# A change to a kernel

A Trainium2 kernel in raw Bass. Each change is traced through the code before it is run; then its result is given, and at the end why.

## The inputs

The reference program's inputs, by name, type and shape:

~~~text
x: float32 [64, 64, 288]
cond_1152: float32 [64, 288]
L0_cond_w_qkv: float32 [288, 864]
L0_cond_b_qkv: float32 [864]
L0_cond_w_proj: float32 [288, 288]
L0_cond_b_proj: float32 [288]
L0_cond_w_fc1: float32 [288, 1152]
L0_cond_b_fc1: float32 [1152]
L0_cond_w_fc2: float32 [1152, 288]
L0_cond_b_fc2: float32 [288]
L0_cond_w_ada: float32 [288, 1728]
L0_cond_b_ada: float32 [1728]
L1_cond_w_adaln: float32 [288, 1728]
L1_cond_b_adaln: float32 [1728]
L1_cond_w_qkv: float32 [288, 864]
L1_cond_b_qkv: float32 [864]
L1_cond_w_proj: float32 [288, 288]
L1_cond_b_proj: float32 [288]
L1_cond_w_gate: float32 [288, 4]
L1_cond_w1: float32 [4, 288, 1152]
L1_cond_b1: float32 [4, 1152]
L1_cond_w2: float32 [4, 1152, 288]
L1_cond_b2: float32 [4, 288]
~~~

## The kernel

This version passes the check below. Parts that the changes do not touch are left out, as marked.

~~~python
import concourse.bass as bass
from concourse import mybir
from contextlib import ExitStack
F32 = mybir.dt.float32
F32R = mybir.dt.float32r
I32 = mybir.dt.int32
ALU = mybir.AluOpType
ACT = mybir.ActivationFunctionType
AX = mybir.AxisListType
P = 128
NSEQ, SEQ, D = 64, 64, 288
HEADS = 16
HD = D // HEADS
HID = 4 * D
EXPERTS = 4
TOKENS = NSEQ * SEQ
TILES = TOKENS // P
BLK = 2 * P
NB = TOKENS // BLK
MCH = HID // P
EPS = 1e-6
LAYERS = 2
TAIL = D - 2 * P
MB = 4 * P
MLP_BLOCKS = (TOKENS // MB, 2 * TOKENS // MB + EXPERTS - 1)
# ... lines 26 to 39 stand in the diff
ST_LN1, ST_QK, ST_SCORE, ST_PV, ST_PROJ, ST_LN2, ST_GATE, ST_ROUTE = range(8)
DEPTH = (ST_LN2, ST_ROUTE)
# ... lines 42 to 47 left out
def build(nc, x, cond, w_qkv, b_qkv, w_proj, b_proj, w_up, b_up, w_down, b_down, w_ada, b_ada,
          w_gate, out):
    ctx = ExitStack()
    with ctx:
        def sb(name, shape, dt=F32):
            return ctx.enter_context(nc.sbuf_tensor(name, shape, dt))
        def sem(name):
            return ctx.enter_context(nc.semaphore(name))
        X = sb("X", [P, TILES, D])
        hs = [sb(f"hs{i}", [P, 5, MB], F32R) for i in range(2)]
# ... lines 58 to 61 left out
        gate_bc = sb("gate_bc", [P, 4, D])
        moda_bc = sb("moda_bc", [P, 2, 2 * D])
        modf_bc = sb("modf_bc", [P, 2, 2 * D])
# ... lines 65 to 71 stand in the diff
        bup = [sb(f"bup{i}", [P, MCH]) for i in range(2)]
        wg = sb("wg", [P, 3, EXPERTS])
# ... lines 74 to 77 left out
        rowmax = [sb(f"rowmax{t}", [P, HEADS]) for t in range(2)]
        rden = [sb(f"rden{t}", [P, HEADS]) for t in range(2)]
        earlier = sb("earlier", [P, P])
# ... lines 81 to 92 left out
        place = sb("place", [P, 4, EXPERTS])
# ... lines 94 to 102 left out
        more = sb("more", [P, EXPERTS, 7])
# ... lines 104 to 124 left out
        class Region:
            def __init__(self, at):
                self.at = at
            def take(self, name, shape, dt=F32):
                n = 4
                for k in shape[1:]:
                    n *= k
                t = nc.alloc_sbuf_tensor_at(name, shape, dt, offset=self.at)
                self.at += (n + 31) // 32 * 32
                assert self.at <= top, (name, self.at, top)
                return t
        ctx.enter_context(nc.sbuf_tensor("fence", [P, (top - base) // 4 - 32], F32))
# ... lines 137 to 141 left out
        upraw = [Region(up_at[i]).take(f"up{i}_raw", [P, 5, HID]) for i in range(2)]
        dnraw = [Region(dn_at[i]).take(f"dn{i}_raw", [P, DN_COLS]) for i in range(2)]
# ... lines 144 to 146 left out
        def dn_lo(i, m0, m1):
            return dn[i][:, DLO + m0 * D:DLO + m1 * D]
# ... lines 149 to 161 stand in the diff
        prob = [r.take(f"prob{t}", [P, HEADS, SEQ]) for t in range(2)]
        probT = [r.take(f"probT{t}", [P, 8 * P]) for t in range(2)]
        blank = r.take("blank", [P, 4, PAYLOAD])
        assert r.at <= dn_at[1] + DN_BYTES
        r = Region(rest_at)
        xh = r.take("xh", [P, 2, D])
# ... lines 168 to 206 left out
        scores = ctx.enter_context(nc.psum_tensor("scores", [P, 1024], F32))
        probT_ps = ctx.enter_context(nc.psum_tensor("probT_ps", [P, 1024], F32))
        gemm = [ctx.enter_context(nc.psum_tensor(f"gemm{i}", [P, 512], F32)) for i in range(2)]
        tbank = [ctx.enter_context(nc.psum_tensor(f"tbank{i}", [P, 512], F32)) for i in range(2)]
# ... lines 211 to 215 left out
        small_in = [sem(f"small_in{l}") for l in range(LAYERS)]
        bias_in, bup_out = map(sem, ("bias_in", "bup_out"))
        gates_out = [sem(f"gates_out{l}") for l in range(LAYERS)]
        wada_in = [sem(f"wada_in{l}") for l in range(LAYERS)]
        w1_in, wdn_in, out_done = map(sem, ("w1_in", "wdn_in", "out_done"))
        gate_in = [sem(f"gate_in{i}") for i in range(2)]
        moda_in, modf_in, blo_in = map(sem, ("moda_in", "modf_in", "blo_in"))
        rows_out = [sem(f"rows_out{i}") for i in range(4)]
        put = [sem(f"put{i}") for i in range(4)]
        blank_done, blank_out, total_out = map(sem, ("blank_done", "blank_out", "total_out"))
        const_done, silu_done, silu_mm, silu_sb = map(sem, ("const_done", "silu_done", "silu_mm", "silu_sb"))
        ada_mm, ada_sb, ada_one = map(sem, ("ada_mm", "ada_sb", "ada_one"))
        w_hi, w_lo, wd_hi, wd_lo, w2_done, bv_done, bv_mm, bp_done, vbd_init = map(sem, (
            "w_hi", "w_lo", "wd_hi", "wd_lo", "w2_done", "bv_done", "bv_mm", "bp_done", "vbd_init"))
        ln_stats, ln_mv, ln_ve, ln_rstd = (
# ... lines 231 to 239 stand in the diff
            "ot_mm", "os_hi", "os_lo", "os_one", "pj_mm", "y_gate", "x_attn"))
        lg_mm, lg_sb, route, chosen, px_mm, px_sb, pos_done, table_step, table_done = map(sem, (
            "lg_mm", "lg_sb", "route", "chosen", "px_mm", "px_sb", "pos_done", "table_step", "table_done"))
        def seven(pe, dst, stationary, moving, w_first, tail=3 * TAIL):
            for n, (ws, xs, rows) in enumerate(PAIRS[:-1] + [(4, 4, tail)]):
                a, b = (ws, xs) if w_first else (xs, ws)
                mm = pe.matmul(dst, stationary(a, rows), moving(b, rows),
                               start=(n == 0), stop=(n == len(PAIRS) - 1))
            return mm
# ... lines 249 to 266 left out
        def split_w1_hi(act, ph, c):
# ... lines 268 to 270 left out
            act.activation(w[:, 0:2, cs], upraw[1 - ph][:, 2:4, cs], ACT.Copy).then_inc(w_hi, 1)
            act.activation(w[0:3 * TAIL, 4, cs], wrawC[0:3 * TAIL, cs], ACT.Copy).then_inc(w_hi, 1)
        def split_w1_lo(dve, ph, c):
# ... lines 274 to 280 left out
            low = w[2 * TAIL:3 * TAIL, 4, cs]
            dve.tensor_tensor(low, wrawC[2 * TAIL:3 * TAIL, cs], low.bitcast(F32), ALU.subtract).then_inc(w_lo, 1)
# ... lines 283 to 299 stand in the diff
            eng.dma_start(bproj_bc[l][:, :], b_proj[l].unsqueeze(0).to_broadcast([P, D])).then_inc(small_in[l], 16)
            if l:
                eng.dma_start(wg[:, 0:2, :], w_gate[0:2 * P, :].rearrange("(s p) n -> p s n", p=P)).then_inc(small_in[l], 16)
                eng.dma_start(wg[0:TAIL, 2, :], w_gate[2 * P:D, :]).then_inc(small_in[l], 16)
        def load_bup(sp):
            sp.dma_start(bup_first[:, :], b_up[0].rearrange("(m p) -> p m", p=P),
                         allow_slow_non_contiguous=True).then_inc(bias_in, 16)
            for e in range(EXPERTS):
                sp.dma_start(bup_all[:, e, :], b_up[1 + e].rearrange("(m p) -> p m", p=P),
                             allow_slow_non_contiguous=True).then_inc(bias_in, 16)
# ... lines 310 to 327 left out
        def ada_product(pe, l, j):
            if j == 0:
                pe.wait_ge(wada_in[l], 48)
            for k, rows in enumerate((P, P, TAIL)):
                mm = pe.matmul(ada_ps[l][j][0:NSEQ, 0:NADA], scT[0:rows, k, :], wada[l][0:rows, k, j * NADA:(j + 1) * NADA],
# ... lines 333 to 345 left out
        with nc.Block() as block:
            @block.sync
            def _(sp):
# ... lines 349 to 359 left out
            def _(pool):
# ... lines 361 to 399 left out
            def _(act):
# ... lines 401 to 407 left out
            def _(pe):
                pe.wait_ge(const_done, 4)
                pe.wait_ge(silu_done, 1)
                for s, (c0, c1) in enumerate(((0, P), (P, 2 * P), (2 * P, D))):
                    mm = pe.transpose(scores[0:c1 - c0, s * NSEQ:(s + 1) * NSEQ], scond[:, c0:c1], ident[0:NSEQ, 0:NSEQ])
# ... lines 413 to 418 left out
            def _(dve):
                dve.wait_ge(silu_mm, 1)
                dve.tensor_copy(scT[:, 0:2, :], scores[:, 0:2 * NSEQ].rearrange("p (s b) -> p s b", s=2))
                dve.tensor_copy(scT[0:TAIL, 2, :], scores[0:TAIL, 2 * NSEQ:3 * NSEQ]).then_inc(silu_sb, 1)
                for l in range(LAYERS):
# ... lines 424 to 427 left out
                    ada_scale(dve, l)
# ... lines 429 to 434 stand in the diff
        def gate_load(sp, l, b):
            for half in range(2):
                sp.dma_start(gate_bc[half * SEQ:(half + 1) * SEQ, 2 * (b % 2):2 * (b % 2) + 2, :],
                             by_half(gate_a[l], 2 * b, 2, half)).then_inc(gate_in[b % 2], 16)
        def mod_load(sp, dst, table, b, done):
            for half in range(2):
                sp.dma_start(dst[half * SEQ:(half + 1) * SEQ, :, :], by_half(table, 2 * b, 2, half)).then_inc(done, 16)
# ... lines 442 to 445 left out
        def attention(l):
# ... lines 447 to 452 left out
            def at(s, k):
                return s - k if 0 <= s - k < NB else None
# ... lines 455 to 457 left out
            def placed(s):
                return routed(s - 1)
# ... lines 460 to 467 left out
            with nc.Block() as block:
                @block.sync
                def _(sp):
# ... lines 471 to 475 left out
                    if l == 0:
                        load_small(sp, 1)
                        load_bup(sp)
# ... lines 479 to 489 stand in the diff
                                sp.dma_start(rows1[n * MB:(n + 1) * MB, :].rearrange("(t p) c -> p t c", p=P),
# ... lines 491 to 494 left out
                        if s == 2:
                            sp.wait_ge(bp_done, 3 * l + 3)
                            sp.dma_start(w5[3 * TAIL + 1:PROJ_TAIL, 4, 3 * D:HID].bitcast(F32),
                                         bproj_lo[3 * TAIL:3 * TAIL + 1, :].bitcast(F32)).then_inc(blo_in, 16)
# ... lines 499 to 506 left out
                        if s == NB + ST_SCORE - 1:
                            sp.wait_ge(s_mm, 4 * L + 4 * NB)
# ... lines 509 to 512 left out
                        if s == NB + ST_PV - 1:
                            sp.wait_ge(pv_mm, 2 * L + 2 * NB)
                            if l == 0:
                                load_w1C(sp, 1)
# ... lines 517 to 530 stand in the diff
                            if b + 2 < NB:
                                gate_load(sp, l, b + 2)
                            if l:
                                sp.wait_ge(x_attn, 2 * L + 2 * b + 2)
                                sp.dma_start(total[b * BLK:(b + 1) * BLK, :].rearrange("(t p) c -> p t c", p=P),
                                             X[:, 2 * b:2 * b + 2, :]).then_inc(total_out, 16)
                        b = at(s, ST_LN1)
# ... lines 538 to 541 left out
                    if l == 0:
                        b = NB - 1
                        sp.wait_ge(ln_h, 2 * NB)
                        sp.dma_start(rows0[b * BLK:(b + 1) * BLK, :].rearrange("(t p) c -> p t c", p=P),
                                     htok[:, row_slots(b), H0:PAYLOAD]).then_inc(rows_out[b % 4], 16)
                        sp.wait_ge(blank_out, 16 * (SLOT_BLOCKS + 1))
# ... lines 548 to 554 stand in the diff
                        pool.memset(blank[:, :, :], 0.0).then_inc(blank_done, 1)
                        pool.wait_ge(blank_done, 1)
# ... lines 557 to 573 left out
                    def body(s):
# ... lines 575 to 583 left out
                        if b is not None:
                            for t in range(2):
                                pool.wait_ge(y_gate, 2 * L + 2 * b + t + 1)
                                pool.tensor_tensor(X[:, 2 * b + t, :], X[:, 2 * b + t, :], y[:, t, :], ALU.add).then_inc(x_attn, 1)
                        b = at(s, ST_LN2)
                        if b is not None:
                            if l:
                                pool.tensor_copy(htok[:, row_slots(b), EXPERTS:H0], ids[:, 2 * b:2 * b + 2, :]).then_inc(ids_done, 1)
                    steps(body)
# ... lines 593 to 602 stand in the diff
                    act.wait_ge(vbd_init, 6 * (l + 1))
                    def high(dst, bank, t, done):
                        ts = slice(t * P, (t + 1) * P)
                        act.activation(dst[:, 0:2, ts], bank[:, 0:2 * P].rearrange("p (s k) -> p s k", s=2), ACT.Copy).then_inc(done, 1)
                        act.activation(dst[0:TAIL, 4, ts], bank[0:TAIL, 2 * P:3 * P], ACT.Copy).then_inc(done, 1)
                        act.activation(dst[2 * TAIL:3 * TAIL, 4, ts], bank[0:TAIL, 2 * P:3 * P], ACT.Copy).then_inc(done, 1)
                    def attn_high(s, t):
                        b = at(s, ST_PROJ)
                        if b is not None:
                            ge(act, pj_mm, 2 * L + 2 * (b - 1) + t + 1)
                            act.wait_ge(ot_mm, 2 * L + 2 * b + t + 1)
                            high(os5, tbank[t], t, os_hi)
# ... lines 615 to 621 stand in the diff
                        b = at(s, ST_PV)
                        if b is not None:
                            ge(act, pv_mm, 2 * L + 2 * (b - 1) + t + 1)
                            for c in range(2):
                                act.wait_ge(pt_mm, 4 * L + 4 * b + 2 * t + c + 1)
                                act.activation(probT[t][:, c * 512:(c + 1) * 512], probT_ps[:, c * 512:(c + 1) * 512],
                                               ACT.Copy).then_inc(pt_sb, 1)
                    def exps(s, t):
                        b = at(s, ST_SCORE)
                        if b is not None:
                            act.wait_ge(s_sub, 4 * L + 4 * b + 2 * t + 2)
                            act.activation(prob[t][:, :, :], prob[t][:, :, :], ACT.Exp, scale=float(HD) ** -0.5).then_inc(s_exp, 1)
                    def body(s):
                        attn_high(s, 0)
                        probs(s, 0)
# ... lines 637 to 644 stand in the diff
                                ge(act, lg_mm, 2 * (b - 1) + t + 1)
                                act.wait_ge(ht_mm, 2 * b + t + 1)
                                bank = probT_ps[:, 512 * t:512 * t + 3 * P]
                                act.activation(hT[t][:, 0:2, :].rearrange("p s k -> p (s k)"), bank[:, 0:2 * P], ACT.Copy).then_inc(ht_sb, 1)
                                act.activation(hT[t][0:TAIL, 2, :], bank[0:TAIL, 2 * P:3 * P], ACT.Copy).then_inc(ht_sb, 1)
                        b = at(s, ST_QK)
                        if b is not None:
                            i = b % 2
                            ge(act, pv_mm, 2 * L + 2 * (b - 2) + 2)
                            for t in range(2):
                                act.wait_ge(v_mm, 2 * L + 2 * b + t + 1)
                                vals = gemm[t][:, 0:D].rearrange("p (h o d) -> p h o d", o=2, d=HD)
                                for half in range(2):
                                    for odd in range(2):
                                        act.activation(
                                            vbd[i][odd * SEQ:(odd + 1) * SEQ, 2 * t + half, :, odd * VW:odd * VW + HD],
# ... lines 661 to 675 stand in the diff
                    steps(body, {} if l else {NB + ST_PROJ - 1: next_weights})
                @block.vector
                def _(dve):
                    def value_bias():
                        dve.wait_ge(small_in[l], 16 * SMALL + 32 * l)
                        dve.memset(onesr[:, :], 1.0).then_inc(bv_done, 1)
                        dve.wait_ge(bv_done, 4 * l + 1)
                        for s in range(3):
                            rows = P if s < 2 else 3 * TAIL
                            dve.tensor_scalar(bvB[0:rows, s, :], onesr[0:rows, :], bv[0:rows, l, s:s + 1], None, ALU.mult).then_inc(bv_done, 1)
# ... lines 686 to 710 left out
                    def softmax_shift(s, t, c):
                        b = at(s, ST_SCORE)
                        if b is None:
                            return
                        heads = slice(c * BANK_HEADS, (c + 1) * BANK_HEADS)
                        sc = scores[:, c * 512:(c + 1) * 512].rearrange("p (h k) -> p h k", k=SEQ)
                        dve.wait_ge(s_mm, 4 * L + 4 * b + 2 * t + c + 1)
                        dve.tensor_reduce(out=rowmax[t][:, heads], in_=sc, axis=AX.X, op=ALU.max).then_inc(s_max, 1)
                        dve.wait_ge(s_max, 4 * L + 4 * b + 2 * t + c + 1)
                        ge(dve, pt_mm, 4 * L + 4 * (b - 1) + 2 * t + c + 1)
                        dve.tensor_tensor(prob[t][:, heads, :], sc,
                                          rowmax[t][:, heads].unsqueeze(2).to_broadcast([P, BANK_HEADS, SEQ]),
                                          ALU.subtract).then_inc(s_sub, 1)
                    def ln_statistics(bs):
                        for k, b in bs.items():
                            for t in range(2):
                                if k:
                                    dve.wait_ge(x_attn, 2 * L + 2 * b + t + 1)
                                dve.bn_stats(out=stats[k][:, t, :], in_=X[:, 2 * b + t, :]).then_inc(ln_stats[k], 1)
                        for k, b in bs.items():
                            dve.wait_ge(ln_stats[k], 2 * L + 2 * b + 2)
                            for t in range(2):
                                dve.bn_aggr(out=meanvar[k][:, t, :], in_=stats[k][:, t, :]).then_inc(ln_mv[k], 1)
                        for k, b in bs.items():
                            dve.wait_ge(ln_mv[k], 2 * L + 2 * b + 2)
                            dve.tensor_scalar(vareps[k][:, :], meanvar[k][:, :, 1], EPS, None, ALU.add).then_inc(ln_ve[k], 1)
# ... lines 737 to 798 left out
                    def block_table():
# ... lines 800 to 819 left out
                        dve.scalar_tensor_tensor(out=table[:, 0, :], in0=eidx[:, :], scalar=float(TOKENS), in1=kidx[:, :],
                                                 op0=ALU.mult, op1=ALU.add).then_inc(table_done, 1)
                        dve.tensor_copy(table[:, 1, :], eidx[:, :]).then_inc(table_done, 1)
                        link2(dve.tensor_tensor(onehot[:, :, :], reached[:, :, 0:4], reached[:, :, 1:5], ALU.subtract))
                        dve.tensor_scalar(barred[:, :, :], onehot[:, :, :], -3.0e38, None, ALU.mult).then_inc(table_done, 1)
                    def body(s):
                        attn_low(s, 0)
                        softmax_shift(s, 0, 0)
# ... lines 828 to 836 stand in the diff
                                dve.wait_ge(gates_out[0], 64)
                                dve.wait_ge(gates_out[1], 64)
                            for t in range(2):
                                dve.wait_ge(pv_mm, 2 * L + 2 * b + t + 1)
                                res = tbank[t][:, 0:HEADS * VW].rearrange("p (h d) -> p h d", d=VW)
                                dve.reciprocal(rden[t][:, :], res[:, :, HD]).then_inc(o_rec, 1)
                                dve.wait_ge(o_rec, 2 * L + 2 * b + t + 1)
# ... lines 844 to 864 stand in the diff
                            ln2(norms[1])
                        b = at(s, ST_GATE)
# ... lines 867 to 874 left out
                            dve.wait_ge(x_rest, 48)
                    def next_weights(c):
# ... lines 877 to 882 stand in the diff
                        for c in range(2):
                            after[NB + ST_PROJ - 1 + c] = next_weights(c)
                    steps(body, after)
                    if l == 0:
# ... lines 887 to 894 stand in the diff
                            mm = pe.matmul(tbank[0][:, 0:D], bvB[0:rows, s, :], w5[0:rows, ws, 3 * D:HID].bitcast(F32),
                                           start=(n == 0), stop=(n == 4))
                        mm.then_inc(bv_mm, 1)
                    def proj_bias_read():
                        pe.wait_ge(bp_done, 3 * l + 3)
                    def transposes(row, bank):
                        for k in range(2):
                            pe.transpose(bank[:, k * P:(k + 1) * P], row[:, k * P:(k + 1) * P], ident[:, :])
                        return pe.transpose(bank[0:TAIL, 2 * P:3 * P], row[:, 2 * P:D], ident[:, :])
                    def score(s, t):
# ... lines 905 to 924 stand in the diff
                            return
                        pe.wait_ge(s_exp, 2 * L + 2 * b + t + 1)
                        pairs = prob[t][:, :, :].rearrange("p h k -> p (h k)")
                        for c in range(2):
                            ge(pe, pt_sb, 4 * L + 4 * b + 2 * t + c - 1)
# ... lines 930 to 933 left out
                            for q in range(4):
                                n = 4 * c + q
                                mm = pe.transpose(probT_ps[:, n * P:(n + 1) * P], pairs[:, n * P:(n + 1) * P], ident[:, :])
                            mm.then_inc(pt_mm, 1)
                    def prefixes(s, q):
                        i = q % 2
                        pe.wait_ge(chosen, q + 1)
                        b = at(s, ST_SCORE)
                        if b is not None:
                            pe.wait_ge(s_sub, 4 * L + 4 * b + 4)
                        ge(pe, px_sb, q)
                        mm = pe.matmul(prefix_ps, earlier[:, :], sel[i][:, :, :].rearrange("p t e -> p (t e)"), start=True, stop=False)
                        by_tile = prefix_ps.rearrange("p (t e) -> p t e", e=EXPERTS)
                        for t in range(3):
                            n = 3 - t
                            mm = pe.matmul(by_tile[:, t + 1:, :], ones[:, :], sel[i][:, t, :].unsqueeze(1).to_broadcast([P, n, EXPERTS]),
                                           start=False, stop=(q == 0 and t == 2))
                        if q:
                            mm = pe.matmul(by_tile, ones[:, :], acc[1 - i][:, :].unsqueeze(1).to_broadcast([P, 4, EXPERTS]),
                                           start=False, stop=True)
                        if q == NB // 2 - 1:
# ... lines 955 to 980 stand in the diff
                            pe.wait_ge(v_sb, 8 * L + 8 * b + 8)
                            for t in range(2):
                                pe.wait_ge(pt_sb, 4 * L + 4 * b + 2 * t + 2)
                                ge(pe, os_lo, 4 * L + 4 * (b - 1) + 2 * t + 2)
                                for n in range(HEADS // 2):
                                    for half in range(2):
                                        mm = pe.matmul(tbank[t][half * SEQ:(half + 1) * SEQ, n * 2 * VW:(n + 1) * 2 * VW],
# ... lines 988 to 993 stand in the diff
                                pe.wait_ge(ln_h, 2 * L + 2 * b + t + 1)
                                if at(s, ST_PV) is not None:
                                    pe.wait_ge(pt_sb, 4 * L + 4 * at(s, ST_PV) + 4)
                                ge(pe, lg_sb, 2 * (b - 1) + t + 1)
                                transposes(row_tile(b, t)[:, H0:PAYLOAD], probT_ps[:, 512 * t:512 * t + 3 * P]).then_inc(ht_mm, 1)
                        b = at(s, ST_QK)
                        if b is not None:
                            for t in range(2):
                                ts = slice(t * P, (t + 1) * P)
# ... lines 1003 to 1010 stand in the diff
                                ts = slice(t * P, (t + 1) * P)
# ... lines 1012 to 1014 left out
                                if b + 1 < NB:
                                    pe.wait_ge(o_norm, 2 * L + 2 * (b + 1) + t + 1)
                                seven(pe, tbank[t][:, 0:D], lambda s, r: os5[0:r, s, ts],
                                      lambda s, r: w5[0:r, s, 3 * D:HID], False, PROJ_TAIL).then_inc(pj_mm, 1)
# ... lines 1019 to 1023 left out
                        if l and b is not None:
                            for t in range(2):
                                pe.wait_ge(ht_sb, 4 * b + 2 * t + 2)
# ... lines 1027 to 1035 stand in the diff
                            for t in range(2):
                                pe.wait_ge(o_norm, 2 * L + 2 * b + t + 1)
                                ge(pe, y_gate, 2 * L + 2 * (b - 1) + t + 1)
                                transposes(o[t], tbank[t]).then_inc(ot_mm, 1)
                        b = at(s, ST_LN1)
                        if b is not None:
# ... lines 1042 to 1048 stand in the diff
        f2_mm = [sem(f"f2_mm{l}") for l in range(LAYERS)]
        gelu_sb = [sem(f"gelu_sb{l}") for l in range(LAYERS)]
        g_hi = [sem(f"g_hi{l}") for l in range(LAYERS)]
        g_lo = [sem(f"g_lo{l}") for l in range(LAYERS)]
        z_bias = [sem(f"z_bias{l}") for l in range(LAYERS)]
        z_gate = [sem(f"z_gate{l}") for l in range(LAYERS)]
        rt_mm = [sem(f"rt_mm{l}") for l in range(LAYERS)]
        m_hi = [sem(f"m_hi{l}") for l in range(LAYERS)]
        m_lo = [sem(f"m_lo{l}") for l in range(LAYERS)]
        rows_in = [[sem(f"rows_in{l}{i}") for i in range(2)] for l in range(LAYERS)]
        zgate_in, x_mlp = map(sem, ("zgate_in", "x_mlp"))
# ... lines 1060 to 1086 left out
        def mlp(l):
# ... lines 1088 to 1094 left out
            with nc.Block() as block:
                @block.sync
                def _(sp):
# ... lines 1098 to 1109 left out
                    def load_half(p, h):
                        c0, c1 = h * HID // 2, (h + 1) * HID // 2
                        if p >= 2:
                            sp.wait_ge(p_out[p % 2][h], half_out(p - 2, h))
                        if is_up(p):
                            e = p // 2
                            parts = ((w_up[1 + e], c0, c1, c0),) if e < EXPERTS else (
# ... lines 1117 to 1199 left out
                def _(pool):
# ... lines 1201 to 1233 left out
                def _(act):
# ... lines 1235 to 1258 left out
                    for n in range(N):
# ... lines 1260 to 1264 left out
                        bias = bup[b % 2] if l else bup_first
# ... lines 1266 to 1273 left out
                def _(dve):
# ... lines 1275 to 1377 left out
                def _(pe):
                    def rows_T(b, k):
# ... lines 1380 to 1387 left out
                        for t in range(4):
                            row = htok[:, 4 * i + t, H0:]
                            n = P if k < 2 else TAIL
                            mm = pe.transpose(bank[0:n, t * P:(t + 1) * P], row[:, k * P:k * P + n], ident[:, :])
# ... lines 1392 to 1402 left out
                    def rows_down(n):
# ... lines 1404 to 1410 left out
                        for t in range(4):
# ... lines 1412 to 1414 left out
                            for q, (a, w) in enumerate(((gelu_hi, dn_hi), (gelu_hi, dn_lo), (gelu_lo, dn_hi))):
                                mm = pe.matmul(down_ps[t], a[n % 3][:, ts], w(i, m, m + 1),
# ... lines 1417 to 1475 left out
~~~

## The check

Each version is built for the chip and then run in the instruction-level simulator with its race detector on. The run must end, and the outputs must be finite and agree with the reference within bounds. A version can fail by a data race, a semaphore race, a deadlock, NaN or inf, wrong values, a read of memory that it has not written, or a refusal by the build. The simulator fills memory that was never written with NaN and refuses most reads of bytes that still belong to an earlier tile.

## Change 1, to the kernel above

~~~diff
--- before.py
+++ after.py
@@ -26,14 +26,12 @@
 SLOT_BLOCKS = EXPERTS * TOKENS // MB + 1
 H0 = EXPERTS + 2
 PAYLOAD = H0 + D
-GROUPS = [(0, 7), (7, 14), (14, 16)]
-KEYS2 = 64
-M2 = KEYS2 + (GROUPS[2][1] - GROUPS[2][0]) * HD
+HG = 4
+HROWS = P // HG
 K_, Q_ = 1, 0
-QK_ITEMS = [[(K_, 0, 0)], [(K_, 1, 0)], [(K_, 2, KEYS2), (Q_, 2, 0)], [(Q_, 0, 0)], [(Q_, 1, 0)]]
-QK_SB = [0, 1, 2, 4, 5, 6]
+QK_ITEMS = [(q, g) for g in range(HEADS // HG) for q in (K_, Q_)]
+NQK = len(QK_ITEMS)
 BANK_HEADS = 512 // SEQ
-SCORE_PARTS = [[(0, 0, 7), (1, 7, 8)], [(1, 8, 14), (2, 14, 16)]]
 PAIRS = [(0, 0, P), (1, 1, P), (0, 2, P), (1, 3, P), (2, 0, P), (3, 1, P), (4, 4, 3 * TAIL)]
 VW = HD + 1
 PROJ_TAIL = 3 * TAIL + 2
@@ -65,7 +63,7 @@
         bproj_lo = sb("bproj_lo", [P, D], F32R)
         y = sb("y", [P, 4, D])
         bproj_bc = [sb(f"bproj_bc{l}", [P, D]) for l in range(LAYERS)]
-        bqk = [sb(f"bqk{l}", [P, 6]) for l in range(LAYERS)]
+        bqk = [sb(f"bqk{l}", [P, 2 * HEADS // HG]) for l in range(LAYERS)]
         bv = sb("bv", [P, LAYERS, 3])
         bup_first = sb("bup_first", [P, MCH])
         bup_all = sb("bup_all", [P, EXPERTS, MCH])
@@ -149,13 +147,11 @@
         def dn_raw(i, m0, m1):
             return dnraw[i][:, DLO + m0 * D:DLO + m1 * D]
         r = Region(up_at[0])
-        kbd = r.take("kbd", [P, HEADS, BLK])
-        qT = [r.take(f"qT{i}", [P, 3, BLK]) for i in range(2)]
+        wqk = r.take("wqk", [P, 5, 2 * HEADS * HROWS], F32R)
         assert r.at <= up_at[0] + UP_BYTES
         r = Region(dn_at[0])
-        kT = r.take("kT", [P, 3, BLK])
+        qkT = [r.take(f"qkT{q}", [P, HEADS // HG, BLK]) for q in range(2)]
         vbd = [r.take(f"vbd{i}", [P, 4, HEADS // 2, 2 * VW]) for i in range(2)]
-        wqk2 = r.take("wqk2", [P, 5, M2], F32R)
         assert r.at <= dn_at[0] + DN_BYTES
         w5 = up[1]
         r = Region(dn_at[1])
@@ -231,9 +227,9 @@
             [sem(f"{n}{k}") for k in range(2)] for n in ("ln_stats", "ln_mv", "ln_ve", "ln_rstd"))
         ln_xc, ln_x, ln_T, ln_c, ln_h = map(sem, ("ln_xc", "ln_x", "ln_T", "ln_c", "ln_h"))
         h_hi, h_lo, ht_mm, ht_sb, ids_done = map(sem, ("h_hi", "h_lo", "ht_mm", "ht_sb", "ids_done"))
-        qk_mm, qk_sb, v_mm, v_sb, kbd_init, kbd_in = map(sem, (
-            "qk_mm", "qk_sb", "v_mm", "v_sb", "kbd_init", "kbd_in"))
-        s_mm, s_max, s_sub, s_exp = map(sem, ("s_mm", "s_max", "s_sub", "s_exp"))
+        qk_mm, qk_sb, v_mm, v_sb = map(sem, (
+            "qk_mm", "qk_sb", "v_mm", "v_sb"))
+        s_row, s_mm, s_max, s_sub, s_exp = map(sem, ("s_row", "s_mm", "s_max", "s_sub", "s_exp"))
         pt_mm, pt_sb, pv_mm, o_rec, o_norm = map(sem, (
             "pt_mm", "pt_sb", "pv_mm", "o_rec", "o_norm"))
         ot_mm, os_hi, os_lo, os_one, pj_mm, y_gate, x_attn = map(sem, (
@@ -283,17 +279,17 @@
         NADA = 6 * D // 4
         ada_ps = [[gemm[0], gemm[1], tbank[0], tbank[1]],
                   [probT_ps[:, 0:512], probT_ps[:, 512:1024], scores[:, 512:1024], scores[:, 0:512]]]
-        SMALL = 6 + 4 + 1
+        SMALL = 2 * HG + 4 + 1
         def load_ada(sp, l):
             sp.dma_start(wada[l][:, 0:2, :], w_ada[l][0:2 * P, :].rearrange("(s p) n -> p s n", p=P)).then_inc(wada_in[l], 16)
             sp.dma_start(wada[l][0:TAIL, 2, :], w_ada[l][2 * P:D, :]).then_inc(wada_in[l], 16)
             sp.dma_start(ada[l][:, :], b_ada[l].unsqueeze(0).to_broadcast([NSEQ, 6 * D])).then_inc(wada_in[l], 16)
         def load_small(eng, l):
-            for g, (h0, h1) in enumerate(GROUPS):
-                for q in range(2):
-                    p0 = KEYS2 if q == K_ and g == 2 else 0
-                    eng.dma_start(bqk[l][p0:p0 + (h1 - h0) * HD, 3 * q + g:3 * q + g + 1],
-                                  b_qkv[l][q * D + h0 * HD:q * D + h1 * HD].unsqueeze(1)).then_inc(small_in[l], 16)
+            for q in range(2):
+                src = bass.AP(b_qkv[l].tensor, b_qkv[l].offset + q * D, [[HG * HD, HG], [1, HROWS], [HD, HEADS // HG]])
+                for h in range(HG):
+                    eng.dma_start(bqk[l][h * HROWS:(h + 1) * HROWS, q * (HEADS // HG):(q + 1) * (HEADS // HG)],
+                                  src[h], allow_slow_non_contiguous=True).then_inc(small_in[l], 16)
             for s, p0, rows in ((0, 0, P), (1, 0, P), (2, 0, TAIL), (2, 2 * TAIL, TAIL)):
                 c0 = 2 * D + s * P
                 eng.dma_start(bv[p0:p0 + rows, l, s:s + 1], b_qkv[l][c0:c0 + rows].unsqueeze(1)).then_inc(small_in[l], 16)
@@ -429,6 +425,12 @@
         def ge(eng, s, value):
             if value > 0:
                 eng.wait_ge(s, value)
+        def head_columns(rows, part):
+            w = w5[0:rows, part, 0:2 * D].bitcast(F32)
+            for q in range(2):
+                dst = wqk[0:rows, part, q * HEADS * HROWS:(q + 1) * HEADS * HROWS]
+                yield (dst.rearrange("p (g h d) -> p h g d", h=HG, d=HROWS),
+                       bass.AP(w.tensor, w.offset + q * D, [list(w.ap[0]), [HG * HD, HG], [HD, HEADS // HG], [1, HROWS]]))
         def by_half(d, first_tile, tiles, half):
             src = d.rearrange("(t h) c -> h t c", h=2)[half, first_tile:first_tile + tiles, :]
             return src.unsqueeze(0).to_broadcast([SEQ, tiles, d.shape[1]])
@@ -479,11 +481,6 @@
                         sp.wait_ge(blank_done, 2)
                         sp.dma_start(total[TOKENS:TOKENS + MB, :].rearrange("(t p) c -> p t c", p=P),
                                      blank[:, :, H0:PAYLOAD]).then_inc(blank_out, 16)
-                    def key_blocks(g):
-                        h0, h1 = GROUPS[g]
-                        for h in range(h0, h1):
-                            rows = slice((h - h0) * HD, (h - h0 + 1) * HD)
-                            sp.dma_start(kbd[rows, h, :], kT[rows, g, :]).then_inc(kbd_in, 16)
                     def body(s):
                         if l == 0:
                             for n in range(2 * s, min(2 * s + 2, SLOT_BLOCKS)):
@@ -517,14 +514,6 @@
                                 load_wdn(sp)
                             else:
                                 load_slot_dn(sp, 0, 0)
-                        b = at(s, ST_QK)
-                        if b is not None:
-                            if b == 0:
-                                sp.wait_ge(kbd_init, l + 1)
-                            ge(sp, s_mm, 4 * L + 4 * b)
-                            for n in range(3):
-                                sp.wait_ge(qk_sb, 6 * L + 6 * b + n + 1)
-                                key_blocks(n)
                         b = at(s, ST_PROJ)
                         if b is not None:
                             sp.wait_ge(y_gate, 2 * L + 2 * b + 2)
@@ -548,7 +537,8 @@
                         sp.wait_ge(bup_out, 16)
                 @block.gpsimd
                 def _(pool):
-                    pool.memset(kbd[:, :, :], 0.0).then_inc(kbd_init, 1)
+                    for dst, src in head_columns(3 * TAIL, 4):
+                        pool.tensor_copy(dst, src).then_inc(w2_done, 1)
                     if l:
                         init_vbd(pool, l)
                     else:
@@ -593,10 +583,9 @@
                 @block.scalar
                 def _(act):
                     act.activation(warm[:, 0:1], mhalf[:, 0:1], ACT.Exp)
-                    c0 = GROUPS[2][0] * HD
-                    for part, rows in ((slice(0, 4), P), (slice(4, 5), 3 * TAIL)):
-                        act.activation(wqk2[0:rows, part, 0:KEYS2], w5[0:rows, part, c0:c0 + KEYS2].bitcast(F32), ACT.Copy).then_inc(w2_done, 1)
-                        act.activation(wqk2[0:rows, part, KEYS2:M2], w5[0:rows, part, D + c0:2 * D].bitcast(F32), ACT.Copy).then_inc(w2_done, 1)
+                    for part in range(2):
+                        for dst, src in head_columns(P, part):
+                            act.activation(dst, src, ACT.Copy).then_inc(w2_done, 1)
                     for t in range(2):
                         act.activation(os5[3 * TAIL:PROJ_TAIL, 4, t * P:(t + 1) * P], ones[3 * TAIL:PROJ_TAIL, :], ACT.Copy).then_inc(os_one, 1)
                     act.wait_ge(small_in[l], 16 * SMALL + 32 * l)
@@ -615,7 +604,7 @@
                     def norm_high(s, t):
                         b = at(s, ST_QK)
                         if b is not None:
-                            ge(act, qk_mm, 5 * L + 5 * (b - 1))
+                            ge(act, qk_mm, NQK * (L + b - 1))
                             act.wait_ge(ln_T, 2 * L + 2 * b + t + 1)
                             high(hs[b % 2], gemm[t], t, h_hi)
                     def probs(s, t):
@@ -637,8 +626,8 @@
                         attn_high(s, 1)
                         norm_high(s, 0)
                         probs(s, 1)
+                        norm_high(s, 1)
                         exps(s, 0)
-                        norm_high(s, 1)
                         b = at(s, ST_GATE)
                         if l and b is not None:
                             for t in range(2):
@@ -661,15 +650,11 @@
                                             vals[half * SEQ:(half + 1) * SEQ, :, odd, :], ACT.Copy).then_inc(v_sb, 1)
                         exps(s, 1)
                         if b is not None:
-                            ge(act, kbd_in, 256 * (L + b))
-                            ge(act, s_mm, 4 * L + 4 * (b - 2) + 4)
-                            for n, item in enumerate(QK_ITEMS):
-                                act.wait_ge(qk_mm, 5 * L + 5 * b + n + 1)
-                                for q, g, p0 in item:
-                                    M = (GROUPS[g][1] - GROUPS[g][0]) * HD
-                                    dst = (qT[i] if q == Q_ else kT)[0:M, g, :]
-                                    act.activation(dst, gemm[n % 2][p0:p0 + M, 0:BLK], ACT.Identity,
-                                                   bias=bqk[l][p0:p0 + M, 3 * q + g:3 * q + g + 1]).then_inc(qk_sb, 1)
+                            for n, (q, g) in enumerate(QK_ITEMS):
+                                col = q * (HEADS // HG) + g
+                                act.wait_ge(qk_mm, NQK * (L + b) + n + 1)
+                                act.activation(qkT[q][:, g, :], gemm[n % 2][:, 0:BLK], ACT.Identity,
+                                               bias=bqk[l][:, col:col + 1]).then_inc(qk_sb, 1)
                     def next_weights():
                         for c in range(SLICES):
                             split_w1_hi(act, 1, c)
@@ -828,9 +813,7 @@
                         softmax_shift(s, 0, 1)
                         attn_low(s, 1)
                         norm_low(s, 0)
-                        softmax_shift(s, 1, 0)
                         norm_low(s, 1)
-                        softmax_shift(s, 1, 1)
                         b = at(s, ST_PV)
                         if b is not None:
                             if l == 0 and b == 0:
@@ -844,21 +827,23 @@
                                 ge(dve, ot_mm, 2 * L + 2 * (b - 1) + t + 1)
                                 dve.tensor_tensor(o[t][:, :].rearrange("p (h d) -> p h d", d=HD), res[:, :, 0:HD],
                                                   rden[t][:, :].unsqueeze(2).to_broadcast([P, HEADS, HD]), ALU.mult).then_inc(o_norm, 1)
+                        softmax_shift(s, 1, 0)
+                        softmax_shift(s, 1, 1)
+                        norms = {k: at(s, st) for k, st in enumerate((ST_LN1, ST_LN2)) if at(s, st) is not None}
+                        if norms:
+                            ln_statistics(norms)
+                        b = at(s, ST_PROJ)
+                        if b is not None:
+                            dve.wait_ge(gate_in[b % 2], 32 * (NB // 2 * l + b // 2 + 1))
+                            for t in range(2):
+                                ge(dve, x_attn, 2 * L + 2 * (b - 1) + t + 1)
+                                dve.wait_ge(pj_mm, 2 * L + 2 * b + t + 1)
+                                dve.tensor_tensor(y[:, t, :], tbank[t][:, 0:D], gate_bc[:, 2 * (b % 2) + t, :], ALU.mult).then_inc(y_gate, 1)
                         q = placed(s)
                         if q is not None:
                             rows_of(q)
                             if q == NB // 2 - 1:
                                 block_table()
-                        norms = {k: at(s, st) for k, st in enumerate((ST_LN1, ST_LN2)) if at(s, st) is not None}
-                        if norms:
-                            ln_statistics(norms)
-                        b = at(s, ST_PROJ)
-                        if b is not None:
-                            dve.wait_ge(gate_in[b % 2], 32 * (NB // 2 * l + b // 2 + 1))
-                            for t in range(2):
-                                ge(dve, x_attn, 2 * L + 2 * (b - 1) + t + 1)
-                                dve.wait_ge(pj_mm, 2 * L + 2 * b + t + 1)
-                                dve.tensor_tensor(y[:, t, :], tbank[t][:, 0:D], gate_bc[:, 2 * (b % 2) + t, :], ALU.mult).then_inc(y_gate, 1)
                         if 0 in norms:
                             ln1(norms[0])
                         if 1 in norms:
@@ -877,6 +862,9 @@
                         return lambda: split_w1_lo(dve, 1, c)
                     if l == 0:
                         dve.wait_ge(x_first, 16)
+                    for part in range(2, 4):
+                        for dst, src in head_columns(P, part):
+                            dve.tensor_copy(dst, src).then_inc(w2_done, 1)
                     value_bias()
                     after = {1: proj_bias, 3: rest_of_x}
                     if l == 0:
@@ -887,8 +875,8 @@
                         split_w1_lo(dve, 1, 2)
                 @block.tensor
                 def _(pe):
-                    pe.wait_ge(w2_done, 4 * (l + 1))
                     pe.wait_ge(os_one, 2 * (l + 1))
+                    pe.wait_ge(w2_done, 10 * (l + 1))
                     def proj_bias():
                         pe.wait_ge(bv_done, 4 * l + 4)
                         for n, (s, ws, rows) in enumerate(((0, 0, P), (0, 2, P), (1, 1, P), (1, 3, P), (2, 4, 3 * TAIL))):
@@ -905,20 +893,23 @@
                         b = at(s, ST_SCORE)
                         if b is None:
                             return
-                        i = b % 2
-                        pe.wait_ge(kbd_in, 256 * (L + b + 1))
-                        pe.wait_ge(qk_sb, 6 * L + 6 * b + 6)
-                        for c, parts in enumerate(SCORE_PARTS):
-                            if t == 0 and c and placed(s - 1) is not None:
-                                pe.wait_ge(px_sb, placed(s - 1) + 1)
-                            ge(pe, s_sub, 4 * L + 4 * b + 2 * t + c - 1)
-                            for g, h0, h1 in parts:
-                                M = (GROUPS[g][1] - GROUPS[g][0]) * HD
+                        pe.wait_ge(qk_sb, NQK * (L + b + 1))
+                        for n, (c, part) in enumerate(((0, 0), (1, 0), (0, 1), (1, 1))):
+                            place = 2 * c + part
+                            if part:
+                                pe.wait_ge(s_row, 4 * L + 4 * b + 2 * t + c + 1)
+                            else:
+                                if t == 0 and c and placed(s - 1) is not None:
+                                    pe.wait_ge(px_sb, placed(s - 1) + 1)
+                                ge(pe, s_sub, 4 * L + 4 * b + 2 * t + c - 1)
+                            rows = slice(place * HROWS, place * HROWS + HD)
+                            for g in range(HEADS // HG):
+                                h = place * (HEADS // HG) + g
                                 for half in range(2):
                                     js = slice((2 * t + half) * SEQ, (2 * t + half + 1) * SEQ)
-                                    mm = pe.matmul(scores[half * SEQ:(half + 1) * SEQ, h0 * SEQ:h1 * SEQ],
-                                                   qT[i][0:M, g, js], kbd[0:M, h0:h1, js], start=True, stop=True)
-                            mm.then_inc(s_mm, 1)
+                                    mm = pe.matmul(scores[half * SEQ:(half + 1) * SEQ, h * SEQ:(h + 1) * SEQ],
+                                                   qkT[Q_][rows, g, js], qkT[K_][rows, g, js], start=True, stop=True)
+                            mm.then_inc(s_mm if part else s_row, 1)
                     def prob_transposes(s, t):
                         b = at(s, ST_PV)
                         if b is None:
@@ -955,26 +946,19 @@
                             mm = pe.matmul(count_ps, ones[:, :], acc[i][:, :], start=True, stop=True)
                         mm.then_inc(px_mm, 1)
                     def queries_keys(b, n):
-                        item = QK_ITEMS[n]
                         if n < 2:
                             pe.wait_ge(v_sb, 8 * L + 8 * b + 4 * n + 4)
                         else:
-                            pe.wait_ge(qk_sb, 6 * L + 6 * b + QK_SB[n - 1])
-                        q, g, _ = item[0]
-                        h0, h1 = GROUPS[g]
-                        M, c0 = (h1 - h0) * HD, q * D + h0 * HD
-                        if len(item) == 1:
-                            mm = seven(pe, gemm[n % 2][0:M, 0:BLK], lambda s, r: w5[0:r, s, c0:c0 + M],
-                                       lambda s, r: hs[b % 2][0:r, s, 0:BLK], True)
-                        else:
-                            mm = seven(pe, gemm[n % 2][0:M2, 0:BLK], lambda s, r: wqk2[0:r, s, :],
-                                       lambda s, r: hs[b % 2][0:r, s, 0:BLK], True)
+                            pe.wait_ge(qk_sb, NQK * (L + b) + n - 1)
+                        q, g = QK_ITEMS[n]
+                        col = (q * (HEADS // HG) + g) * P
+                        mm = seven(pe, gemm[n % 2][:, 0:BLK], lambda s, r: wqk[0:r, s, col:col + P],
+                                   lambda s, r: hs[b % 2][0:r, s, 0:BLK], True)
                         mm.then_inc(qk_mm, 1)
                     def body(s):
                         prob_transposes(s, 0)
                         score(s, 0)
                         prob_transposes(s, 1)
-                        score(s, 1)
                         b = at(s, ST_PV)
                         if b is not None:
                             i = b % 2
@@ -988,6 +972,7 @@
                                                        probT[t][:, n * P + half * SEQ:n * P + (half + 1) * SEQ],
                                                        vbd[i][:, 2 * t + half, n, :], start=True, stop=True)
                                 mm.then_inc(pv_mm, 1)
+                        score(s, 1)
                         b = at(s, ST_GATE)
                         if l and b is not None:
                             for t in range(2):
@@ -1003,8 +988,6 @@
                                 pe.wait_ge(h_lo, 4 * L + 4 * b + 2 * t + 2)
                                 seven(pe, gemm[t][:, 0:D], lambda s, r: hs[b % 2][0:r, s, ts],
                                       lambda s, r: w5[0:r, s, 2 * D:3 * D], False).then_inc(v_mm, 1)
-                        if placed(s) is not None:
-                            prefixes(s, placed(s))
                         b = at(s, ST_PROJ)
                         if b is not None:
                             for t in range(2):
@@ -1027,9 +1010,11 @@
                                 for k, rows in enumerate((P, P, TAIL)):
                                     mm = pe.matmul(logits_ps[t], hT[t][0:rows, k, :], wg[0:rows, k, :], start=(k == 0), stop=(k == 2))
                                 mm.then_inc(lg_mm, 1)
+                        if placed(s) is not None:
+                            prefixes(s, placed(s))
                         b = at(s, ST_QK)
                         if b is not None:
-                            for n in range(2, len(QK_ITEMS)):
+                            for n in range(2, NQK):
                                 queries_keys(b, n)
                         b = at(s, ST_PV)
                         if b is not None:
@@ -1042,7 +1027,7 @@
                             for t in range(2):
                                 pe.wait_ge(ln_x, 2 * L + 2 * b + t + 1)
                                 if at(s, ST_QK) is not None:
-                                    pe.wait_ge(qk_sb, 6 * L + 6 * at(s, ST_QK) + QK_SB[5 - t] if t else 6 * L + 6 * at(s, ST_QK) + 6)
+                                    pe.wait_ge(qk_sb, NQK * (L + at(s, ST_QK)) + NQK - 1 + t)
                                 transposes(xh[:, t, :], gemm[t]).then_inc(ln_T, 1)
                     steps(body, {0: proj_bias, 2: proj_bias_read})
         f1_mm = [sem(f"f1_mm{l}") for l in range(LAYERS)]
~~~

### Trace

1. Hunks in order.
- Constants: `HG`=4, `HROWS`=32, `NQK`=8; `GROUPS`, `QK_SB`, `SCORE_PARTS` go.
- `bqk` grows from 6 to 8 columns.
- Regions: `wqk` replaces `kbd`/`qT` in up[0]; `qkT` replaces `kT`/`wqk2` in dn[0], moving `vbd`.
- Semaphores: `kbd_init`, `kbd_in` go; `s_row` comes.
- `SMALL`, `load_small`: 8 bias DMAs per layer.
- `head_columns` added.
- SP: `key_blocks` and its loop go.
- Pool: memset of `kbd` replaced by copies of part 4.
- ACT: copies parts 0 and 1; new `qk_mm` counts; `norm_high(s, 1)` moves ahead of `exps(s, 0)`; the qk drain is rewritten without two waits.
- DVE: shifts for t=1 move after PV, `rows_of` after the `y` product; copies of parts 2 and 3 are added.
- PE: `w2_done` 10, new `score`, `queries_keys`, `score(s, 1)` after PV, `prefixes` later, new ln_T wait.

2. Space. `wqk` is 5·1024·4 = 20480 B; up rows are 5·1152·4 = 23040 B. dn[0] now holds 2·4096 + 2·4864 = 17920 B. The unchanged dn[1] region holds 8192 + 8192 + 4704 = 21088 B under the same `DN_BYTES`, so 17920 fits.

3. `head_columns` indices. Destination column is q·512 + g·128 + h·32 + d; source column is q·288 + 72h + 18g + d. Slot (h, g) is therefore head 4h+g. Does the last slot run out of the row? q=1, h=3, g=3, d=31 gives 589, past 2D=576 but inside the 1152-element row of that part: it reads value weights, written and finite. The partition step is `w.ap[0]`, so dim 0 alone steps partitions. Part 4 has 96 rows, all that `seven` reads of it. Three free dims on each operand, SBUF only, so ACT, DVE and Pool may do it.

4. Bias. `src[h]` is [[1,32],[18,4]] at q·D+72h: partition 32h+p, column 4q+g gets element p of head 4h+g, as in step 3. Largest index is 589 of 864. All 128 partitions of `bqk` are written. DMAs: 2·4 + 4 + 1 = 13 = `SMALL`, and `wait_ge(small_in[l], 16 * SMALL + 32 * l)` takes the full total.

5. `w2_done`: Pool 2, ACT 2·2, DVE 2·2, sum 10 per layer. PE waits for 10, then 20, always the total, so no subset can satisfy it. Does a writer of `w5` overlap these reads? The `blo_in` DMA touches row 97, columns from 864; the copies stop at row 95 of part 4 and column 589. None of the three copying engines waits on PE before its copies in the printed lines (DVE waits only `x_first`).

6. Is single-buffered `qkT` overwritten while `score` still reads the previous block? The removed ACT waits were `kbd_in` and `s_mm` of b-2. In step s=5, ACT drains block 4 while PE scores block 3. ACT first waits `qk_mm` NQK·(L+4)+1, from `queries_keys(4, 0)`. For n≥2 the printed calls stand after `score(s, 1)`. The n<2 calls are in omitted lines, but those two need `v_sb` of block 4 (8·4+4), which needs `v_mm`, issued after `score(s, 1)`. Matmuls complete in program order according to the Trainium skill's TensorE page, so `qk_mm` arrives only after every score matmul of block 3 has finished reading. The other direction is `pe.wait_ge(qk_sb, NQK * (L + b + 1))`. Both directions are closed.

7. gemm banks. Item n writes gemm[n%2] after `qk_sb` NQK·(L+b)+n-1, meaning item n-2 is drained: n=2 needs 1, n=7 needs 6. LN transposes wait for 7 (item 6, gemm[0]) at t=0 and 8 (item 7, gemm[1]) at t=1. `norm_high` waits 8(L+b-1), so `hs[b % 2]` is free of block b-2.

8. Score layout. Place 2c+part uses partitions 32·place to +17, start 0/32/64/96, and heads 4·place+g. Bank 0 gets heads 0-7 and bank 1 heads 8-15, matching `softmax_shift`. Stationary queries 18×64, moving keys 18×64, output partitions 0 or 64. Each matmul is its own start/stop group, so cleared bits cost nothing.

9. Row tiles in one bank: the Trainium skill's PSUM page says two TensorE writes from different row tiles into one bank collide unless synchronised. Places 0 and 1 share bank 0. Order is place 0 (bank 0), 2 (bank 1), 1 (bank 0), 3 (bank 1). `s_row` increments at the end of places 0 and 2; block 0, t=0: place 1 waits 1, place 3 waits 2. For t=1 they wait 3 and 4; block 1 begins at 5. Does t=1 place 0 collide with t=0 place 1? It waits `s_sub` 4b+1, which DVE gives after `s_mm` 4b+1. The next block's place 0 waits 4b-1, the t=1, c=0 subtraction. Bank 1 follows with 4b+2 and 4b. All are separated by completion waits.

10. Prefix matmuls. Printed waits are `s_sub` 4b+4 before them and `px_sb` before the next c=1 score, so the move leaves scores bank 1 guarded. `prefix_ps` is defined out of sight; the waits are unchanged in kind.

11. Deadlock search, middle step. PE: transposes 0, score 0, transposes 1, PV, score 1, V, PROJ, items 0-1, prefixes, items 2-7. DVE: `attn_low(s, 0)`, shifts 0, the other low parts, PV, shifts 1, statistics, y, `rows_of`. PV needs `pt_sb` for t=1, from ACT `probs(s, 1)`, which precedes `exps(s, 0)`. DVE PV needs `pv_mm`, given before score 1. Score 1 needs the t=0 subtractions, done before DVE's PV. V needs `h_lo`, already ahead on DVE, fed by the earlier `norm_high`. PROJ needs `o_norm`, ahead of shifts 1. ACT `exps(s, 1)` needs shifts 1, which need only score 1. DVE takes `pj_mm` then `px_mm`, the order PE produces. No cycle. Omitted Pool lines might use `rows_of` before adding `y`; DVE's `y` waits only for x_attn of the previous block, so no loop forms through it.

12. Ends. Block 0: negative waits are skipped by `ge`. Last block: SP waits `s_mm` 4L+4NB at step NB+1 before the next load. That count follows all `qk_sb` and hence every read of `wqk`; dn[0] is reloaded after the last `pv_mm`. SP's wait holds back no gate load that work ahead of score 1 needs, since gates are loaded two blocks ahead.

13. Names. `place` inside `score` is local and does not disturb the buffer `place`. Removed names appear in no printed surviving line. How layer 0 sets up `vbd` is omitted, so its new offset against other setup buffers cannot be checked.

14. Weighing: no fault was followed to a failure. The riskiest new access is the ACT write of single-buffered `qkT`, closed by `act.wait_ge(qk_mm, NQK * (L + b) + n + 1)` with in-order matmul completion; next is the pair of row tiles per bank, closed by the `s_row` wait. The forecast is a pass, with residual doubt over omitted aliases.

Verdict before the run: it passes the check (chance of passing: 82 in 100).

### Result

The version passed the check. It also gave the right result on a Trainium2 chip.

## Why change 1 passed

A near version failed with a data race:

~~~text
PsumBankConflict: PSUM bank conflict (core 0): PE WRITE(scores) and the earlier PE WRITE(scores) both use PSUM bank 0, partitions 0-31, and nothing orders them: the earlier instruction is PE instruction #115 and engine PE is only synchronized with PE instructions through #108. PSUM collision: two Tensor Engine matmuls from different row tiles (stationary operands at SBUF partitions 0 and 32, tiling mode 32x64) write the same PSUM bank quadrant (partitions 0-63 and 0-63) without ordering. The PE array runs different row tiles of one tiling mode concurrently; on trn2 this is NRT error 1004 (PSUM_COLLISION) at 4 or more fp32 columns per matmul and silently wrong sums at 1-2 columns.
[cut]
~~~

From that version to this one (the hunks that bear on the fault; 12 others are left out):

~~~diff
--- before.py
+++ after.py
@@ -230,5 +230,5 @@
         qk_mm, qk_sb, v_mm, v_sb = map(sem, (
             "qk_mm", "qk_sb", "v_mm", "v_sb"))
-        s_mm, s_max, s_sub, s_exp = map(sem, ("s_mm", "s_max", "s_sub", "s_exp"))
+        s_row, s_mm, s_max, s_sub, s_exp = map(sem, ("s_row", "s_mm", "s_max", "s_sub", "s_exp"))
         pt_mm, pt_sb, pv_mm, o_rec, o_norm = map(sem, (
             "pt_mm", "pt_sb", "pv_mm", "o_rec", "o_norm"))
@@ -287,5 +287,5 @@
         def load_small(eng, l):
             for q in range(2):
-                src = bass.AP(b_qkv[l].tensor, b_qkv[l].offset + q * D, [[HD, HG], [1, HROWS], [HG * HD, HEADS // HG]])
+                src = bass.AP(b_qkv[l].tensor, b_qkv[l].offset + q * D, [[HG * HD, HG], [1, HROWS], [HD, HEADS // HG]])
                 for h in range(HG):
                     eng.dma_start(bqk[l][h * HROWS:(h + 1) * HROWS, q * (HEADS // HG):(q + 1) * (HEADS // HG)],
@@ -428,6 +428,8 @@
         def head_columns(rows, part):
             w = w5[0:rows, part, 0:2 * D].bitcast(F32)
-            src = bass.AP(w.tensor, w.offset, [list(w.ap[0]), [HD, 2 * HEADS], [1, HROWS]])
-            return wqk[0:rows, part, :].rearrange("p (h d) -> p h d", d=HROWS), src
+            for q in range(2):
+                dst = wqk[0:rows, part, q * HEADS * HROWS:(q + 1) * HEADS * HROWS]
+                yield (dst.rearrange("p (g h d) -> p h g d", h=HG, d=HROWS),
+                       bass.AP(w.tensor, w.offset + q * D, [list(w.ap[0]), [HG * HD, HG], [HD, HEADS // HG], [1, HROWS]]))
         def by_half(d, first_tile, tiles, half):
             src = d.rearrange("(t h) c -> h t c", h=2)[half, first_tile:first_tile + tiles, :]
@@ -892,16 +894,21 @@
                         if b is None:
                             return
-                        for c in range(2):
-                            pe.wait_ge(qk_sb, NQK * (L + b) + NQK // 2 * (c + 1))
-                            if t == 0 and c and placed(s - 1) is not None:
-                                pe.wait_ge(px_sb, placed(s - 1) + 1)
-                            ge(pe, s_sub, 4 * L + 4 * b + 2 * t + c - 1)
-                            for h in range(c * BANK_HEADS, (c + 1) * BANK_HEADS):
-                                rows = slice(h % HG * HROWS, h % HG * HROWS + HD)
+                        pe.wait_ge(qk_sb, NQK * (L + b + 1))
+                        for n, (c, part) in enumerate(((0, 0), (1, 0), (0, 1), (1, 1))):
+                            place = 2 * c + part
+                            if part:
+                                pe.wait_ge(s_row, 4 * L + 4 * b + 2 * t + c + 1)
+                            else:
+                                if t == 0 and c and placed(s - 1) is not None:
+                                    pe.wait_ge(px_sb, placed(s - 1) + 1)
+                                ge(pe, s_sub, 4 * L + 4 * b + 2 * t + c - 1)
+                            rows = slice(place * HROWS, place * HROWS + HD)
+                            for g in range(HEADS // HG):
+                                h = place * (HEADS // HG) + g
                                 for half in range(2):
                                     js = slice((2 * t + half) * SEQ, (2 * t + half + 1) * SEQ)
                                     mm = pe.matmul(scores[half * SEQ:(half + 1) * SEQ, h * SEQ:(h + 1) * SEQ],
-                                                   qkT[Q_][rows, h // HG, js], qkT[K_][rows, h // HG, js], start=True, stop=True)
-                            mm.then_inc(s_mm, 1)
+                                                   qkT[Q_][rows, g, js], qkT[K_][rows, g, js], start=True, stop=True)
+                            mm.then_inc(s_mm if part else s_row, 1)
                     def prob_transposes(s, t):
                         b = at(s, ST_PV)
~~~

The easiest place to break is PE's new `score`. Heads sit at stationary partitions 0, 32, 64 and 96, so they use different row tiles, and two such tiles share each bank.

The near version took `rows = slice(h % HG * HROWS, ...)` for consecutive heads of one bank, with no wait between them. Head 0 (partition 0) and head 1 (partition 32) both write bank 0, likely the pair in the message, which names stationary partitions 0 and 32 and syncs PE only through #108 against #115.

The deciding rule is in the message and on the Trainium skill's PSUM page: different row tiles of one tiling mode may not write one bank quadrant unordered. In-order matmul completion does not prevent that overlap.

Here `place` fixes one row tile for four heads. Places 0 and 2 write banks 0 and 1. Places 1 and 3 return to those banks only after `pe.wait_ge(s_row, 4 * L + 4 * b + 2 * t + c + 1)`. Reuse by the next `t` or block is held by `ge(pe, s_sub, ...)`. The `h g` regrouping in `head_columns` and the `[HG * HD, HG]` bias pattern put heads 4·place+g on that place.

The passing version was right on a chip. The near version on a chip is not run; the message and the skill page give error 1004 at 4 or more columns, and each matmul here has 64.

The trace in hindsight. The forecast was right. Step 9 decided it; its waits recount as 1, 2, 3, 4, then 5, with `s_sub` 4b+1 and 4b-1 for bank 0, 4b+2 and 4b for bank 1. Step 14 ranked this risk second, behind `qkT`, though its closing line is right.

Step 11 is false twice. "which need only score 1": `softmax_shift` also waits `pt_mm` 4L+4(b-1)+2t+c+1 and `s_max`; PE issues those transposes before `score(s, 1)`, so no cycle. "DVE's `y` waits only for x_attn of the previous block": it also waits `gate_in` and `pj_mm`.

Steps 6, 10, 11, 12 and 13 leaned partly on left-out lines: items 0 and 1, `prefix_ps`, `rows_of`, the reloads, `vbd` setup. The pass settles those doubts for the tested run.

To carry over. When small-K matmuls are moved to different 32-partition row tiles, list which row tiles of one tiling mode write each PSUM bank quadrant and require a wait or an explicit drain between any two that differ, since PE program order does not keep them apart.
